# A change to a kernel

A Trainium2 kernel in raw Bass. Each change is traced through the code before it is run; then its result is given, and at the end why.

## The inputs

From the reference program:

~~~python
kernel_name = 'mk_xattn_ffn_d4_seqx_r8_1b00a1'
~~~

The reference program's inputs, by name, type and shape:

~~~text
x: float32 [32, 56, 128]
ctx_1024: float32 [32, 1500, 128]
mask_BxS2_ik0: int32 [32, 1500]
mask_BxS2_bk0: bool [32, 1500]
L0_xattn_Wq: float32 [128, 128]
L0_xattn_bq: float32 [128]
L0_xattn_Wk: float32 [128, 128]
L0_xattn_bk: float32 [128]
L0_ffn_gate_w: float32 [8, 128]
L0_ffn_gate_b: float32 [8]
L0_ffn_w1: float32 [8, 512, 128]
L0_ffn_b1: float32 [8, 512]
L0_ffn_w2: float32 [8, 128, 512]
L0_ffn_b2: float32 [8, 128]
L1_xattn_Wq: float32 [128, 128]
L1_xattn_bq: float32 [128]
L1_xattn_Wk: float32 [128, 128]
L1_xattn_bk: float32 [128]
L1_xattn_Wv: float32 [128, 128]
L1_xattn_bv: float32 [128]
L1_xattn_Wo: float32 [128, 128]
L1_xattn_bo: float32 [128]
L1_ffn_gate_w: float32 [128, 8]
L1_ffn_gate_b: float32 [8]
L1_ffn_w1: float32 [8, 128, 512]
L1_ffn_b1: float32 [8, 512]
L1_ffn_w2: float32 [8, 512, 128]
L1_ffn_b2: float32 [8, 128]
L2_xattn_w_q: float32 [128, 128]
L2_xattn_w_k: float32 [128, 128]
L2_xattn_w_v: float32 [128, 128]
L2_xattn_w_o: float32 [128, 128]
L2_ffn_w1: float32 [128, 512]
L2_ffn_b1: float32 [512]
L2_ffn_w2: float32 [512, 128]
L2_ffn_b2: float32 [128]
L3_xattn_ln_x_w: float32 [128]
L3_xattn_ln_x_b: float32 [128]
L3_xattn_ln_l_w: float32 [128]
L3_xattn_ln_l_b: float32 [128]
L3_xattn_Wq: float32 [128, 512]
L3_xattn_Wkv: float32 [128, 1024]
L3_xattn_q_scale: float32 [64]
L3_xattn_k_scale: float32 [64]
L3_xattn_Wo: float32 [512, 128]
L3_xattn_ln_o_w: float32 [128]
L3_xattn_ln_o_b: float32 [128]
L3_ffn_gate_w: float32 [2, 128]
L3_ffn_w1: float32 [2, 128, 512]
L3_ffn_b1: float32 [2, 512]
L3_ffn_w2: float32 [2, 512, 128]
L3_ffn_b2: float32 [2, 128]
L3_ffn_sw1: float32 [128, 512]
L3_ffn_sb1: float32 [512]
L3_ffn_sw2: float32 [512, 128]
L3_ffn_sb2: float32 [128]
~~~

## The kernel

This version passes the check below. Parts that the changes do not touch are left out, as marked.

~~~python
from contextlib import ExitStack
import concourse.bass as bass
from concourse import mybir
F32 = mybir.dt.float32
F32R = mybir.dt.float32r
I32 = mybir.dt.int32
ALU = mybir.AluOpType
ACT = mybir.ActivationFunctionType
AX = mybir.AxisListType
B, SQ, D = 32, 56, 128
SK = 1500
KT = 12
# ... lines 13 to 16 left out
NKC = 3
# ... lines 18 to 22 left out
NG, HG = 2, 8
# ... lines 24 to 39 left out
def one_ahead(eng, first, step, last):
# ... lines 41 to 47 left out
    last(B - 1, 1, B // 2 - 1)
def following(u, i):
    return (1 - u, i) if u == 0 else (0, i + 1)
def nothing(b, u, i):
    pass
def wait(eng, sem, value):
    if not isinstance(value, int) or value > 0:
        eng.wait_ge(sem, value)
# ... lines 56 to 89 left out
def layer_norm(nc, s, name, src, dst, weight=None, bias=None, add_to=None):
    n0, scaled0 = s.norms * NCH, s.scaled_steps
    steps = 1 + (weight is not None) + (add_to is not None)
    s.norms += 1
    s.scaled_steps += steps * NCH
    with ExitStack() as ctx:
# ... lines 96 to 121 left out
        def _(dve):
# ... lines 123 to 126 left out
            for c in range(NCH):
# ... lines 128 to 132 left out
                if weight is not None:
# ... lines 134 to 136 left out
                if add_to is not None:
# ... lines 138 to 140 left out
def project(nc, s, pairs):
    n0 = s.products
    s.products += len(pairs) * NCH
    with nc.Block() as block:
# ... lines 145 to 155 left out
        def _(dve):
            n = 0
            for dst, w, src, bias, scale in pairs:
                for c in range(NCH):
                    dve.wait_ge(s.product_made, n0 + n + 1)
                    nc.vector.tensor_scalar(dst[:, c * CH:(c + 1) * CH], s.ps[0:w.shape[1], n % 8, 0:CH],
                                            0.0 if bias is None else bias, scale, ALU.add, ALU.mult)\
# ... lines 163 to 172 left out
def attention_one_head(nc, s, a):
    with ExitStack() as ctx:
        def sb(name, shape, dt=F32):
            return ctx.enter_context(nc.sbuf_tensor(f"a0_{name}", shape, dt))
        sems = []
        def sem(name):
            sems.append(ctx.enter_context(nc.semaphore(f"a0_{name}")))
# ... lines 180 to 221 left out
        def _(pool):
# ... lines 223 to 226 left out
            def step(b, u, i):
                take_queries(b + 1, *following(u, i))
            one_ahead(pool, take_queries, step, nothing)
        @block.tensor
        def _(pe):
# ... lines 232 to 270 left out
            def step(b, u, i):
                scores(b, u)
                score_rows(b + 1, 1 - u)
                if not (isinstance(b, int) and b == 0):
                    outputs(b - 1, 1 - u, i - 1 if u == 0 else i)
                turn_maxima(b + 1, 1 - u)
            def last(b, u, i):
# ... lines 278 to 280 left out
            one_ahead(pe, first, step, last)
# ... lines 282 to 291 left out
        def _(dve):
# ... lines 293 to 328 left out
            def step(b, u, i):
                later = not (isinstance(b, int) and b == 0)
                round_keys(b + 1, *following(u, i))
                if later:
                    sums(b - 1, 1 - u)
                maxima(b + 1, 1 - u)
                if later:
                    outputs(b - 1)
                shifts(b + 1, 1 - u)
            def last(b, u, i):
# ... lines 339 to 342 left out
            one_ahead(dve, first, step, last)
        batches.close()
        clear(nc, sems)
def mixture(nc, s, a, layer, norm, top2):
    with ExitStack() as ctx:
        def sb(name, shape, dt=F32):
            return ctx.enter_context(nc.sbuf_tensor(f"{layer}f_{name}", shape, dt))
        sems = []
        def sem(name):
            sems.append(ctx.enter_context(nc.semaphore(f"{layer}f_{name}")))
# ... lines 353 to 379 left out
        with nc.Block() as block:
# ... lines 381 to 409 left out
            def _(dve):
# ... lines 411 to 424 left out
                def choose(values, chosen):
                    chain(nc.vector.tensor_reduce(row_max[:, :], values[:, :, :], AX.X, ALU.max))
                    chain(nc.vector.tensor_tensor(eq[:, :, :], values[:, :, :], bcast(row_max[:, :], E, 2), ALU.is_equal))
# ... lines 428 to 520 left out
def attention_16_heads(nc, s, a, layer, masked, biased):
    with ExitStack() as ctx:
        def sb(name, shape, dt=F32):
            return ctx.enter_context(nc.sbuf_tensor(f"{layer}a_{name}", shape, dt))
        def sem(name):
            return ctx.enter_context(nc.semaphore(f"{layer}a_{name}"))
# ... lines 527 to 548 left out
        inv = sb("inv", [D, 4 * SQ])
        if masked:
            mask_i = sb("mask_i", [D, SK], I32)
            mask_n = [sb(f"mask_n{u}", [KP, KT], I32) for u in range(2)]
            neg_row, valid_row = sb("neg_row", [D, SK]), sb("valid_row", [D, SK])
            neg_col = sb("neg_col", [KP, 2, KT])
            carrier = sb("carrier", [1, RT * NKC])
        prep_loaded, zeroed, cut, prep = sem("prep_loaded"), sem("zeroed"), sem("cut"), sem("prep")
        with nc.Block() as block:
            @block.gpsimd
            def _(pool):
                nc.gpsimd.memset(wo_quad[:, :, :], 0.0).then_inc(zeroed, 1)
                nc.gpsimd.memset(bv_quad[:, :], 0.0).then_inc(zeroed, 1)
                nc.gpsimd.memset(bias[:, :], 0.0).then_inc(zeroed, 1)
                nc.gpsimd.memset(bias_q[:, :], 0.0).then_inc(zeroed, 1)
                nc.gpsimd.memset(bias_k[:, :], 0.0).then_inc(zeroed, 1)
                nc.gpsimd.memset(acc[:, :], 0.0).then_inc(zeroed, 1)
                for u in range(2):
                    nc.gpsimd.memset(v[u][:, :, :, DK:DK + 1], 1.0).then_inc(zeroed, 1)
                nc.gpsimd.memset(head_mask[:, :], 1.0).then_inc(zeroed, 1)
                pool.wait_ge(zeroed, 9)
                nc.gpsimd.affine_select(out=head_mask[:, :], in_=head_mask[:, :], compare_op=ALU.is_ge, fill=0.0,
                                        base=0, pattern=[[-DK, H16]], channel_multiplier=1).then_inc(cut, 1)
                pool.wait_ge(cut, 1)
                nc.gpsimd.affine_select(out=head_mask[:, :], in_=head_mask[:, :], compare_op=ALU.is_ge, fill=0.0,
                                        base=DK - 1, pattern=[[DK, H16]], channel_multiplier=-1).then_inc(cut, 1)
            @block.vector
            def _(dve):
                for g in range(NG):
                    for u in range(2):
                        nc.vector.tensor_copy(k_hi[g][u][GF:, :], s.ones[GF:GF + 2, 0:1].broadcast_to([2, SK]))\
                            .then_inc(prep, 1)
                dve.wait_ge(cut, 2)
                nc.vector.tensor_tensor(group_mask[:, :], head_mask[:, 0:HG], head_mask[:, HG:], ALU.add).then_inc(prep, 1)
                nc.vector.tensor_copy(sum_rows[:, :, :], bcast(s.ident[:, DK:D:32], 32, 2)).then_inc(prep, 1)
            @block.sync
            def _(sp):
                for twice in range(2):
                    for w, name in ((wq, "WqT"), (wk, "WkT")):
                        sp.dma_start(w[:, :, twice, :], a[f"{layer}_{name}"].rearrange("i (g f) -> i g f", g=NG))\
                            .then_inc(prep_loaded, 16)
                sp.dma_start(wv[:, :], a[f"{layer}_WvT"]).then_inc(prep_loaded, 16)
                sp.wait_ge(zeroed, 9)
                n = 5
                for j in range(4):
                    sp.dma_start(wo_quad[32 * j:32 * j + DK, :, :],
                                 a[f"{layer}_WoT"][j])\
                        .then_inc(prep_loaded, 16)
                    n += 1
                    if biased:
                        sp.dma_start(bv_quad[32 * j:32 * j + DK, :],
                                     a[f"{layer}_bv"][j])\
                            .then_inc(prep_loaded, 16)
                        n += 1
                if biased:
                    sp.dma_start(bias[:, :], a[f"{layer}_bo"]).then_inc(prep_loaded, 16)
                    n += 1
                    for column, name in ((bias_q, "bq"), (bias_k, "bk")):
                        for g in range(NG):
                            for twice in range(2):
                                sp.dma_start(column[twice * GF:(twice + 1) * GF, g:g + 1],
                                             a[f"{layer}_{name}"][g * GF:(g + 1) * GF]).then_inc(prep_loaded, 16)
                                n += 1
                sp.wait_ge(prep_loaded, 16 * n)
        project(nc, s, [(q[g], wq[:, g].rearrange("i r f -> i (r f)"), s.xn, bias_q[:, g:g + 1], float(DK) ** -0.5)
                        for g in range(NG)])
        loaded = [sem("even_loaded"), sem("odd_loaded")]
        (q_split, qd_made, masks_made, k_both_made, k_hi_made, k_lo_made, scratch_dve, scratch_act, k_rows,
         max_made, max_turned, max_split, row_moved, scores_made, probs_made, probs_used, acc_taken, sums_made,
         inverted, normed, products) = (
            sem(n) for n in ("q_split", "qd_made", "masks_made", "k_both_made", "k_hi_made", "k_lo_made", "scratch_dve", "scratch_act", "k_rows", "max_made", "max_turned", "max_split",
                             "row_moved", "scores_made", "probs_made", "probs_used", "acc_taken", "sums_made",
                             "inverted", "normed", "products"))
        NV = 3
        NK = NG * NKC
        ROWS = RT * NKC
        ND = NK + ROWS
        NL = 3 if masked else 1
        JT = RT // NG
        slots = [[] for t in range(KT)]
# ... lines 629 to 637 stand in the diff
        def emptied_by_dve(item):
            return len([kind for kind, n in order[:order.index(item) + 1] if kind != "values"])
# ... lines 640 to 650 stand in the diff
        batches = ExitStack()
        block = batches.enter_context(nc.Block())
        @block.sync
        def _(sp):
            def fetch(b, u):
                wait(sp, products, b * (NK + NV) - (NK + NV))
                sp.dma_start(ctx_T[u][:, :, :], a["ctx_T"][bass.ds(b, 1)].rearrange("a d (t p) -> (a d) t p", t=KT))\
                    .then_inc(loaded[u], 16)
                if masked:
                    wait(sp, masks_made, b * 3)
                    sp.dma_start(mask_i[:, :], a["mask_T"][bass.ds(b, 1)].broadcast_to([D, SK]))\
                        .then_inc(loaded[u], 16)
                    sp.dma_start(mask_n[u][:, :], a["mask_N"][bass.ds(b, 1)].rearrange("a (p t) -> (a p) t", t=KT))\
                        .then_inc(loaded[u], 16)
            def move_rows(b, u):
                sp.wait_ge(max_split, b * 2 + 2)
                wait(sp, scores_made, b * KT - KT)
                for k, part in enumerate((max_hi, max_lo)):
                    for g in range(NG):
                        sp.dma_start(q_shift[g][u][GF + k:GF + k + 1, :].bitcast(F32),
                                     part[g * (RT // 2):(g + 1) * (RT // 2), u, :].bitcast(F32)).then_inc(row_moved, 16)
            fetch(0, 0)
            fetch(1, 1)
            move_rows(0, 0)
            fetch(2, 0)
            move_rows(1, 1)
            fetch(3, 1)
            move_rows(2, 0)
            with sp.Fori(1, B // 2 - 1) as j:
                fetch(j * 2 + 2, 0)
                move_rows(j * 2 + 1, 1)
                fetch(j * 2 + 3, 1)
                move_rows(j * 2 + 2, 0)
            move_rows(B - 1, 1)
        @block.gpsimd
        def _(pool):
            def take_queries(b, u, g):
                for n, (part, dst) in enumerate(((q[g], q_both[g][u][:, :]), (q_lo[g], q_shift[g][u][0:GF, :]))):
                    rows = dst.shape[0]
                    nc.gpsimd.tensor_tensor(dst.rearrange("p (h q) -> p h q", h=HG),
                                            bcast(part[:, batch_of(b)], HG, 1), bcast(group_mask[0:rows, :], SQ, 2),
                                            ALU.mult).then_inc(qd_made, 1)
                    pool.wait_ge(qd_made, b * 4 + 2 * g + n + 1)
            def take_keys_lo(b, u, n):
                pool.wait_ge(k_both_made, b * NK + n + 1)
                lo = k_both[n % 2][u][GF:, n // 2 * KC:(n // 2 + 1) * KC]
                nc.gpsimd.tensor_tensor(lo, k_full[n % 2][GF:, :], lo.bitcast(F32), ALU.subtract).then_inc(k_lo_made, 1)
                pool.wait_ge(k_lo_made, b * NK + n + 1)
            def prepare(b, u, i):
                pool.wait_ge(q_split, 4 * NCH)
                wait(pool, scores_made, b * KT - KT)
                for n in range(NK):
                    take_keys_lo(b, u, n)
                    if n < NG:
                        take_queries(b, u, n)
            def step(b, u, i):
                prepare(b + 1, *following(u, i))
            one_ahead(pool, prepare, step, nothing)
        @block.tensor
        def _(pe):
            def keys_product(b, u, i, n):
                if n == 0:
                    pe.wait_ge(loaded[u], i * (16 * NL) + 16 * NL)
                wait_for_bank(pe, b, ("keys", n))
                k = n // 2
                nc.tensor.matmul(s.ps[:, bank(("keys", n)), 0:KC], wk[:, n % 2].rearrange("i r f -> i (r f)"),
                                 ctx_T[u][:, :, :].rearrange("d t p -> d (t p)")[:, k * KC:(k + 1) * KC],
                                 start=True, stop=True).then_inc(products, 1)
            def values_product(b, u, i, g):
                wait_for_bank(pe, b, ("values", g))
                for t in range(4):
                    mm = nc.tensor.matmul(s.ps[0:KP, bank(("values", g)), t * D:(t + 1) * D], ctx_T[u][:, 4 * g + t, :],
                                          wv[:, :], start=True, stop=True, skip_group_check=True)
                mm.then_inc(products, 1)
            def score_rows(b, u, i, n):
                t, k, g = rows_of(n)
                j = t % JT
                if j == 0:
                    pe.wait_ge(k_hi_made, b * NK + n // JT + 1)
                    pe.wait_ge(qd_made, b * 4 + 2 * g + 1)
                wait_for_bank(pe, b, ("rows", n))
                nc.tensor.matmul(s.ps[0:RW, bank(("rows", n)), 0:KC], q_both[g][u][0:GF, j * RW:(j + 1) * RW],
                                 k_hi[g][u][0:GF, k * KC:(k + 1) * KC], start=True, stop=True).then_inc(k_rows, 1)
            make = {"keys": keys_product, "values": values_product, "rows": score_rows}
            def turn(b, u):
                pe.wait_ge(max_made, b + 1)
                wait(pe, normed, b - 1)
                nc.tensor.transpose(s.ps[0:RT, 7, 0:RW], max_col[:, u, :], s.ident[0:RW, 0:RW]).then_inc(max_turned, 1)
            def values(b, u, t):
                pe.wait_ge(probs_made, b * KT + t + 1)
                if t == 0:
                    wait(pe, acc_taken, b * 4)
                for h in range(H16):
                    j, c = h % 4, h // 4
                    mm = nc.tensor.matmul(s.ps[32 * j:32 * j + DK + 1, 6, c * SQ:(c + 1) * SQ], v[u][:, t, h, :],
                                          probs[t % 2][:, h * SQ:(h + 1) * SQ], start=(t == 0 and c == 0),
                                          stop=(t == KT - 1), skip_group_check=True)
                mm.then_inc(probs_used, 1)
            def spread_sums(b, split):
                pe.wait_ge(acc_taken, b * 4 + 4)
                pe.wait_ge(max_split, split)
# ... lines 752 to 757 stand in the diff
                    ahead = [] if last else slots[t]
                    wait(pe, probs_made, b * KT + t - 1)
                    tile = slice(t * KP, (t + 1) * KP)
# ... lines 761 to 791 stand in the diff
        def _(act):
            def take_keys(b, u, n):
                act.wait_ge(scratch_dve, b * ND + emptied_by_dve(("keys", n)))
                wait(act, scores_made, b * KT - KT)
                cols = slice(n // 2 * KC, (n // 2 + 1) * KC)
                nc.scalar.activation(k_both[n % 2][u][:, cols], k_full[n % 2][:, :], ACT.Copy).then_inc(k_both_made, 1)
                nc.scalar.activation(k_hi[n % 2][u][0:GF, cols], k_full[n % 2][0:GF, :], ACT.Copy).then_inc(k_hi_made, 1)
            def take_values(b, u, g):
                if g == 0:
                    wait(act, probs_used, b * KT - KT)
                act.wait_ge(products, b * (NK + NV) + NK + g + 1)
                nc.scalar.activation(v[u][:, 4 * g:4 * g + 4, :, 0:DK],
                                     s.ps[0:KP, bank(("values", g)), :].rearrange("p (t h d) -> p t h d", t=4, h=H16),
                                     ACT.Copy).then_inc(scratch_act, 1)
            take = {"keys": take_keys, "values": take_values}
            def first(b, u, i):
                for kind, n in order:
                    if kind in take:
                        take[kind](b, u, n)
            def step(b, u, i, last=False):
                for t in range(KT):
                    act.wait_ge(scores_made, b * KT + t + 1)
                    wait(act, probs_used, b * KT + t - 1)
                    if masked and t == 0:
                        act.wait_ge(masks_made, b * 3 + 3)
                    nc.scalar.activation(probs[t % 2][:, :].rearrange("p (h c) -> p h c", h=2),
                                         s.ps[0:KP, 2 * (t % 2):2 * (t % 2) + 2, 0:HQ // 2], ACT.Exp,
                                         bias=neg_col[:, u, t:t + 1] if masked else 0.0).then_inc(probs_made, 1)
                    for kind, n in [] if last else slots[t]:
                        if kind in take:
                            take[kind](b + 1, 1 - u, n)
                act.wait_ge(probs_used, b * KT + KT)
                wait(act, normed, b)
                for j in range(4):
                    rows = slice(32 * j, 32 * j + DK + 1)
                    nc.scalar.activation(acc[rows, :], s.ps[rows, 6, 0:4 * SQ], ACT.Copy).then_inc(acc_taken, 1)
            def end(b, u, i):
                step(b, u, i, last=True)
            one_ahead(act, first, step, end)
        @block.vector
        def _(dve):
            for n in range(NG * NCH):
                g, c = n // NCH, n % NCH
                cols, rounded = slice(c * CH, (c + 1) * CH), q_both[c // 2][c % 2]
                if g:
                    dve.wait_ge(q_split, 2 * (n - NCH) + 2)
                nc.vector.tensor_copy(rounded[0:GF, :], q[g][0:GF, cols]).then_inc(q_split, 1)
                dve.wait_ge(q_split, 2 * n + 1)
                nc.vector.tensor_tensor(q_lo[g][:, cols], q[g][0:GF, cols], rounded[0:GF, :].bitcast(F32), ALU.subtract)\
                    .then_inc(q_split, 1)
            def empty_keys(b, n):
                g, cols = n % 2, slice(n // 2 * KC, (n // 2 + 1) * KC)
                product = s.ps[:, bank(("keys", n)), 0:KC]
                dve.wait_ge(products, b * (NK + NV) + n + 1)
                wait(dve, k_lo_made, b * NK + n - 1)
                wait(dve, k_hi_made, b * NK + n - 1)
                if masked:
                    nc.vector.scalar_tensor_tensor(k_full[n % 2][:, :], product, bias_k[:, g:g + 1], valid_row[:, cols],
                                                   ALU.add, ALU.mult).then_inc(scratch_dve, 1)
                else:
                    nc.vector.tensor_scalar(k_full[n % 2][:, :], product, bias_k[:, g:g + 1], None, ALU.add)\
                        .then_inc(scratch_dve, 1)
            def empty_rows(b, u, n):
                t, k, g = rows_of(n)
                scores, best = s.ps[0:RW, bank(("rows", n)), 0:KC], chunk_max[:, u, t, k:k + 1]
                dve.wait_ge(k_rows, b * ROWS + n + 1)
                if masked:
                    nc.vector.memset(carrier[:, n:n + 1], 0.0)
                    nc.vector.tensor_tensor_reduce(scores, scores, neg_row[0:RW, k * KC:(k + 1) * KC], 1.0, -3e38,
                                                   ALU.add, ALU.max, best).then_inc(scratch_dve, 1)
                else:
                    nc.vector.tensor_reduce(best, scores, AX.X, ALU.max).then_inc(scratch_dve, 1)
            def prepare(b, u, i, before=None):
                if masked:
                    dve.wait_ge(loaded[u], i * (16 * NL) + 16 * NL)
                    nc.vector.tensor_scalar(neg_row[:, :], mask_i[:, :], 0.0, MASKED, ALU.is_equal, ALU.mult)\
                        .then_inc(masks_made, 1)
                    nc.vector.tensor_scalar(valid_row[:, :], mask_i[:, :], 0.0, None, ALU.not_equal)\
                        .then_inc(masks_made, 1)
                    wait(dve, probs_made, b * KT - KT)
                    nc.vector.tensor_scalar(neg_col[:, u, :], mask_n[u][:, :], 0.0, MASKED, ALU.is_equal, ALU.mult)\
                        .then_inc(masks_made, 1)
                    dve.wait_ge(masks_made, b * 3 + 3)
                for kind, n in order:
                    if kind == "keys":
                        empty_keys(b, n)
                        if n == 2 and before is not None:
                            norm(before)
                    elif kind == "rows":
                        empty_rows(b, u, n)
                dve.wait_ge(scratch_dve, b * ND + ND)
                wait(dve, max_turned, b - 1)
                nc.vector.tensor_reduce(max_col[:, u, :], chunk_max[:, u, :, :], AX.X, ALU.max, negate=True)\
                    .then_inc(max_made, 1)
            def split(b, u):
                dve.wait_ge(max_turned, b + 1)
                wait(dve, row_moved, b * 64 - 64)
                nc.vector.tensor_copy(max_hi[:, u, :], s.ps[0:RT, 7, 0:RW]).then_inc(max_split, 1)
                dve.wait_ge(max_split, b * 2 + 1)
                nc.vector.tensor_tensor(max_lo[:, u, :], s.ps[0:RT, 7, 0:RW], max_hi[:, u, :].bitcast(F32), ALU.subtract)\
                    .then_inc(max_split, 1)
            def norm(b):
                dve.wait_ge(sums_made, b + 1)
                nc.vector.reciprocal(inv[:, :], s.ps[:, 7, 256:256 + 4 * SQ]).then_inc(inverted, 1)
                dve.wait_ge(inverted, b + 1)
                nc.vector.tensor_tensor(heads_out[:, :, batch_of(b)], acc[:, :].rearrange("p (c q) -> p c q", c=4),
                                        inv[:, :].rearrange("p (c q) -> p c q", c=4), ALU.mult).then_inc(normed, 1)
            def first(b, u, i):
                prepare(b, u, i)
                split(b, u)
            def step(b, u, i):
                prepare(b + 1, *following(u, i), before=None if isinstance(b, int) and b == 0 else b - 1)
                split(b + 1, 1 - u)
            def end(b, u, i):
                norm(b - 1)
                norm(b)
            one_ahead(dve, first, step, end)
        batches.close()
        output_projection(nc, s, layer, heads_out, wo_quad, bv_quad, bias[:, 0:1])
def output_projection(nc, s, name, heads_out, wo_quad, bv_quad, bias):
    with ExitStack() as ctx:
        biased, product_made, added = (ctx.enter_context(nc.semaphore(f"{name}_{n}"))
                                       for n in ("biased", "product_made", "added"))
        block = ctx.enter_context(nc.Block())
        @block.tensor
        def _(pe):
            for c in range(NCH):
                pe.wait_ge(biased, c + 1)
                for g in range(4):
                    mm = nc.tensor.matmul(s.ps[:, c, 0:CH], wo_quad[:, g, :], heads_out[:, g, c * CH:(c + 1) * CH],
                                          start=(g == 0), stop=(g == 3))
                mm.then_inc(product_made, 1)
        @block.gpsimd
        def _(pool):
            for c in range(NCH):
                cols = heads_out[:, :, c * CH:(c + 1) * CH]
                nc.gpsimd.tensor_tensor(cols, cols, bcast(bv_quad[:, :], CH, 2), ALU.add).then_inc(biased, 1)
        @block.vector
        def _(dve):
            for c in range(NCH):
                dve.wait_ge(product_made, c + 1)
                nc.vector.scalar_tensor_tensor(s.x_T[:, c * CH:(c + 1) * CH], s.ps[:, c, 0:CH], bias,
                                               s.x_T[:, c * CH:(c + 1) * CH], ALU.add, ALU.add).then_inc(added, 1)
def quantized(nc, s, a):
    with ExitStack() as ctx:
        def sb(name, shape, dt=F32):
            return ctx.enter_context(nc.sbuf_tensor(f"q2_{name}", shape, dt))
        def sem(name):
            return ctx.enter_context(nc.semaphore(f"q2_{name}"))
        w1, w2, b1, b2 = sb("w1", [D, HID]), sb("w2", [D, HT, D]), sb("b1", [D, HT]), sb("b2", [D, 1])
        quarter = sb("quarter", [D, 1])
        h, clamped, cell, y0, y1, hq = (sb(n, [D, HT, CH]) for n in ("h", "clamped", "cell", "y0", "y1", "hq"))
        out = sb("out", [D, CH])
        load(nc, s, [(w1[:, :], a["L2_w1"]), (w2[:, :, :].rearrange("p j o -> p (j o)"), a["L2_w2"]),
                           (b1[:, :], a["L2_b1"]), (b2[:, :], a["L2_b2"])])
        ready, hidden_made, scaled, step, cells, ends, sloped, out_made = (
            sem(n) for n in ("ready", "hidden_made", "scaled", "step", "cells", "ends", "sloped", "out_made"))
        start_at_one(nc, [scaled, step, out_made])
        STEPS = 12
        block = ctx.enter_context(nc.Block())
        @block.tensor
        def _(pe):
            with pe.Fori(0, NCH) as c:
                pe.wait_ge(scaled, 1 + c * HT)
                for j in range(HT):
                    nc.tensor.matmul(s.ps[:, j, 0:CH], w1[:, j * D:(j + 1) * D], s.xn[:, bass.ds(c * CH, CH)],
                                     start=True, stop=True).then_inc(hidden_made, 1)
                pe.wait_ge(step, 1 + c * STEPS + 9)
                for j in range(HT):
                    mm = nc.tensor.matmul(s.ps[:, 4, 0:CH], w2[:, j, :], hq[:, j, :], start=(j == 0), stop=(j == HT - 1))
# ... lines 962 to 1013 left out
def routed(nc, s, a):
    NE = 3
    with ExitStack() as ctx:
        def sb(name, shape, dt=F32):
            return ctx.enter_context(nc.sbuf_tensor(f"r3_{name}", shape, dt))
        def sem(name):
            return ctx.enter_context(nc.semaphore(f"r3_{name}"))
# ... lines 1021 to 1037 left out
        def _(pe):
            pe.wait_ge(ready, 2)
            with pe.Fori(0, NCH) as c:
# ... lines 1041 to 1047 left out
                order = [2, 0, 1]
                for n in range(NT + 2):
                    if n < NT:
                        e, j = order[n // HT], n % HT
# ... lines 1052 to 1060 left out
                    if n >= 2:
                        m = n - 2
                        pe.wait_ge(hidden_taken, 1 + c * NT + m + 1)
                        nc.tensor.matmul(s.ps[:, 4, 0:CH], w2[:, order[m // HT] * HT + m % HT, :], hidden[:, m % 4, :],
# ... lines 1065 to 1097 left out
def attention_latents(nc, s, a):
    with ExitStack() as ctx:
        def sb(name, shape, dt=F32):
            return ctx.enter_context(nc.sbuf_tensor(f"l3_{name}", shape, dt))
        def sem(name):
            return ctx.enter_context(nc.semaphore(f"l3_{name}"))
# ... lines 1104 to 1117 left out
        with ExitStack() as sub:
            def tmp(name, shape, dt=F32):
                return sub.enter_context(nc.sbuf_tensor(f"l3_{name}", shape, dt))
# ... lines 1121 to 1128 left out
            made, step, q_made, squared, norms_made, std, spread_made = (
                sub.enter_context(nc.semaphore(f"l3q_{n}")) for n in
# ... lines 1131 to 1218 left out
        NG = KT // 4
# ... lines 1220 to 1252 left out
        def rows(t):
# ... lines 1254 to 1256 left out
        def staged(eng, first, step, last):
# ... lines 1258 to 1264 left out
            last(B - 1, 1, B // 2 - 1)
# ... lines 1266 to 1277 left out
        def _(pool):
# ... lines 1279 to 1288 left out
            def subtract_maxima(b):
                pool.wait_ge(shift_made, b + 1)
                for t in range(T):
                    r = rows(t)
# ... lines 1293 to 1305 left out
            def last(b, u, i):
                subtract_maxima(b)
            staged(pool, first, step, last)
        @block.tensor
        def _(pe):
            def turn_context(b, u, g):
# ... lines 1312 to 1315 left out
                elif g < NG:
# ... lines 1317 to 1327 left out
            def key_product(b, u, t):
                if t == 0:
                    pe.wait_ge(xnT_made, b * NG + NG)
                elif t == 1:
# ... lines 1332 to 1334 left out
                nc.tensor.matmul(s.ps[0:rows(t), t % 2, 0:HID], xnT[u][:, t * KP:t * KP + rows(t)], wk[:, :],
# ... lines 1336 to 1344 left out
            def score_product(b, u, t):
# ... lines 1346 to 1348 left out
                nc.tensor.matmul(s.ps[0:rows(t), 2 + t % 2, 0:HQ3], xnT[u][:, t * KP:t * KP + rows(t)], G[:, :],
# ... lines 1350 to 1426 left out
            def last(b, u, i):
# ... lines 1428 to 1434 left out
            staged(pe, first, step, last)
        @block.scalar
        def _(act):
# ... lines 1438 to 1455 left out
            def square(b, t):
                act.wait_ge(k_made, b * T + t + 1)
                wait(act, reduced, b * T + t - 1)
                nc.scalar.activation(squares[0:rows(t), t % 2, :], s.ps[0:rows(t), t % 2, 0:HID], ACT.Square)\
# ... lines 1460 to 1470 left out
            def exp(b, t):
                act.wait_ge(shifted, b * T + t + 1)
                nc.scalar.activation(S[0:rows(t), t, :], S[0:rows(t), t, :], ACT.Exp).then_inc(exps_made, 1)
# ... lines 1474 to 1501 left out
            def last(b, u, i):
# ... lines 1503 to 1506 left out
            staged(act, first, step, last)
        @block.vector
        def _(dve):
# ... lines 1510 to 1535 left out
            def reduce_squares(b, t):
                if t == 0:
                    wait(dve, root_made, b)
                r = rows(t)
# ... lines 1540 to 1548 left out
            def scale_scores(b, u, t):
                r = rows(t)
# ... lines 1551 to 1561 left out
            def raise_top(b, t):
                r = rows(t)
# ... lines 1564 to 1644 left out
            def last(b, u, i):
# ... lines 1646 to 1651 left out
            staged(dve, first, step, last)
# ... lines 1653 to 1655 left out
def build(nc, a, out_T, phases=PHASES, only=False):
    with ExitStack() as ctx:
        def sb(name, shape, dt=F32):
            return ctx.enter_context(nc.sbuf_tensor(name, shape, dt))
        def sem(name):
            return ctx.enter_context(nc.semaphore(name))
# ... lines 1662 to 1743 left out
def kernel(**inputs):
# ... lines 1745 to 1749 left out
    a = {k: nc.dram_tensor(f"in_{k}", v.shape, mybir.dt.from_np(v.dtype), kind="ExternalInput").ap()
         for k, v in arrays.items()}
    out_T = nc.dram_tensor("out_T", [D, TOK], F32, kind="ExternalOutput").ap()
# ... lines 1753 to 1755 left out
~~~

## The check

Each version is built for the chip and then run in the instruction-level simulator with its race detector on. The run must end, and the outputs must be finite and agree with the reference within bounds. A version can fail by a data race, a semaphore race, a deadlock, NaN or inf, wrong values, a read of memory that it has not written, or a refusal by the build. The simulator fills memory that was never written with NaN and refuses most reads of bytes that still belong to an earlier tile.

## Change 1, to the kernel above

~~~diff
--- before.py
+++ after.py
@@ -629,9 +629,9 @@
         for n in range(NK):
             slots[n].append(("keys", n))
         for n in range(ROWS):
-            slots[3 + n // 3].append(("rows", n))
+            slots[2 + n // 3].append(("rows", n))
         for g in range(NV):
-            slots[NK + g].append(("values", g))
+            slots[KT - 3 + (g + 1) // 2].append(("values", g))
         order = [item for slot in slots for item in slot]
         def bank(item):
             return 4 + order.index(item) % 2
@@ -640,11 +640,13 @@
         def wait_for_bank(pe, b, item):
             k = order.index(item)
             if k < 2:
-                wait(pe, scratch_dve, b * ND)
-            elif order[k - 2][0] == "values":
-                pe.wait_ge(scratch_act, b * NV + order[k - 2][1] + 1)
+                b, before = b - 1, [other for other in order if bank(other) == bank(item)][-1]
             else:
-                pe.wait_ge(scratch_dve, b * ND + emptied_by_dve(order[k - 2]))
+                before = order[k - 2]
+            if before[0] == "values":
+                wait(pe, scratch_act, b * NV + before[1] + 1)
+            else:
+                wait(pe, scratch_dve, b * ND + emptied_by_dve(before))
         def rows_of(n):
             m, j = n // JT, n % JT
             return (m % NG) * JT + j, m // NG, m % NG
@@ -752,6 +754,7 @@
                 nc.tensor.matmul(s.ps[:, 7, 256:256 + 4 * SQ], sum_rows[:, :, :].rearrange("p j i -> p (j i)"),
                                  acc[:, :], start=True, stop=True).then_inc(sums_made, 1)
             def step(b, u, i, last=False):
+                later = not (isinstance(b, int) and b == 0)
                 pe.wait_ge(k_lo_made, b * NK + NK)
                 pe.wait_ge(qd_made, b * 4 + 4)
                 for t in range(KT):
@@ -761,31 +764,33 @@
                     for g in range(NG):
                         nc.tensor.matmul(s.ps[0:KP, 2 * (t % 2) + g, 0:GC], k_both[g][u][:, tile], q_both[g][u][:, :],
                                          start=True, stop=False)
+                    if t == 0 and later:
+                        values(b - 1, 1 - u, KT - 1)
+                    for kind, n in ahead[:1]:
+                        make[kind](b + 1, *following(u, i), n)
                     if t == 0:
-                        for kind, n in ahead[:2]:
-                            make[kind](b + 1, *following(u, i), n)
                         pe.wait_ge(row_moved, b * 64 + 64)
                     for g in range(NG):
                         mm = nc.tensor.matmul(s.ps[0:KP, 2 * (t % 2) + g, 0:GC], k_hi[g][u][:, tile], q_shift[g][u][:, :],
                                               start=False, stop=True)
                     mm.then_inc(scores_made, 1)
+                    for kind, n in ahead[1:2]:
+                        make[kind](b + 1, *following(u, i), n)
                     if t:
-                        for kind, n in ahead[:2]:
-                            make[kind](b + 1, *following(u, i), n)
                         values(b, u, t - 1)
                     for kind, n in ahead[2:]:
                         make[kind](b + 1, *following(u, i), n)
-                    if t == 2 and not (isinstance(b, int) and b == 0):
+                    if t == 2 and later:
                         spread_sums(b - 1, b * 2 + 2)
-                    if t == KT - 1 and not last:
+                    if t == KT - 2 and not last:
                         turn(b + 1, 1 - u)
-                values(b, u, KT - 1)
             def first(b, u, i):
                 for kind, n in order:
                     make[kind](b, u, i, n)
                 turn(b, u)
             def end(b, u, i):
                 step(b, u, i, last=True)
+                values(b, u, KT - 1)
                 spread_sums(b, b * 2 + 2)
             one_ahead(pe, first, step, end)
         @block.scalar
~~~

### Trace

1. The diff, hunk by hunk.
 - Slots: rows move from `3 + n // 3` to `2 + n // 3`; values move from slots 6, 7, 8 to `KT - 3 + (g + 1) // 2`. `order`, `bank` (4 or 5) and `emptied_by_dve` follow.
 - `wait_for_bank`: the case `k < 2` now looks at the previous batch's last item in the same bank, on `scratch_act` or `scratch_dve`.
 - `step`: adds `later`.
 - Tile loop: the last `values` of a batch moves to t == 0 of the next step (bank 6, `probs_used`). The items of `ahead` are split in three: the first before the second score pair, the second after it, the rest after `values`. `turn` moves from t = 11 to t = 10 (bank 7).
 - `end`: issues the final `values` itself.

2. Slots by hand. `NK = NG * NKC` = 6, NV = 3, KT = 12. Keys are appended first, so slot 0 = [k0], slot 1 = [k1], slot 2 = [k2, r0, r1, r2], slot 3 = [k3, r3, r4, r5], and so on. The line giving RT is left out; heads 16 times 56 queries and the later uses suggest RT = 8, hence ROWS = 24 and ND = 30. Rows then fill slots 2 to 9, v0 comes last in slot 9, and slot 10 = [v1, v2]. The order has 33 items: k0 0, k1 1, k2 2, r0 3, r1 4, r2 5, ..., r23 29, v0 30, v1 31, v2 32. The first six places do not depend on RT.

3. Does the new `k < 2` branch name the right predecessor? k0 is in bank 4, whose last user is v2 (index 32): the wait is `scratch_act` >= (b-1)*3+3. k1 is in bank 5, last user v1: (b-1)*3+2. For b = 0 these are 0 and -1, which `wait` skips. For b = 2 they are 6 and 5, the counts after batch 1's v2 and v1. ScalarE increments once per `take_values`, in g order, so the counts are right. v2 has v0 before it and waits for `scratch_act` b*3+1. Banks 4 and 5 are protected.

4. Do rows find their keys early enough? `score_rows` waits for `k_hi_made` at `b * NK + n // JT + 1` at the start of each JT group. With JT = 4, r0 needs k0 (slot 0), r4 in slot 3 needs k1, r8 in slot 4 needs k2, and r20 in slot 8 needs k5 from slot 5. Each key product precedes its rows on the PE queue.

5. The moved `values`. At step 1, t = 0, PE writes banks 0 and 1 after `probs_made` >= 11, then `values(0, 1, 11)`-style work waits for `probs_made` >= 12 (the buffer is `1 - u` = 0). ScalarE's exp 11 of batch 0 needs only `scores_made` 12 and `probs_used` 10, both produced in step 0. ScalarE then waits `probs_used` >= 12, which that moved call supplies, and copies `acc`. `values(1, u, 0)` at t = 1 waits `acc_taken` 4, so bank 6 is not overwritten while being read. No cycle arises here.

6. `turn` at t = 10. It waits `max_made` >= b+2, which needs all rows of batch b+1; the last, r23, is issued at t = 9. VectorE needs no later PE work for that except `norm`, which is where the next question lies.

7. Where does VectorE stand among these items? In `prepare(b + 1, ..., before=b - 1)` it walks `order`: k0, k1, k2, then `if n == 2 and before is not None: norm(before)`, and only then r0. `norm` begins with `dve.wait_ge(sums_made, b + 1)`. The only increment of `sums_made` is the matmul in `spread_sums`. PE calls it at `if t == 2 and later: spread_sums(b - 1, b * 2 + 2)`, printed after the loop over `ahead[2:]`. Before the change slot 2 held only k2; now three rows stand in it. Does a row in slot 2 need VectorE to get past `norm`?

8. Step b = 0: `before` is None, so VectorE empties all of batch 1 without `norm`, and PE's `later` is False. This step runs through.

9. Step b = 1, t = 0 and 1. k0 and k1 of batch 2 are issued with satisfied waits (`scratch_act` 6 and 5). VectorE's `prepare(2)` empties them: `scratch_dve` reaches 61, 62.

10. Step b = 1, t = 2; `ahead` = [k2, r0, r1, r2].
 - `ahead[:1]`: k2 (index 2) waits for k0 emptied, 61. Issued. VectorE empties it after `k_lo_made` and `k_hi_made` 13, giving 63.
 - VectorE enters `norm(0)` and waits `sums_made` >= 1. Its value is 0.
 - `ahead[1:2]`: r0 (index 3) waits for k1 emptied, 62. Issued; `k_rows` rises, but VectorE is in `norm`.
 - `values(1, u, 1)` needs exp 1, which ScalarE can do.
 - `ahead[2:]`: r1 (index 4) waits for k2 emptied, 63. Issued.
 - r2 (index 5): k = 5, so `before = order[3]`, r0. `emptied_by_dve` of r0 is 4, so the wait is `scratch_dve` >= 2*30 + 4 = 64. The value is 63.

11. Can anything else raise `scratch_dve` to 64? Only `empty_keys` and `empty_rows` on VectorE increment it, and the next one is `empty_rows` for r0, behind `norm(0)` on the same in-order queue. Can anything raise `sums_made`? Only `spread_sums(0, 4)`, which PE issues after r2. PE waits on VectorE and VectorE on PE: a closed cycle. The Trainium skill lets TensorE's queue pull only LDWEIGHTS ahead, with matmuls in program order, so no reordering rescues it. The cycle does not depend on RT, since another ND shifts both value and threshold alike.

12. Remaining places. `end` issues `values` before `spread_sums`, so the last batch's sums would include tile 11. `spread_sums(b - 1)` at t = 2 follows the moved `values` and waits `acc_taken`, which is sound. Neither is reached past step 1.

13. Weighing. No race showed in banks 4 to 7 up to the stop, and the build has no printed reason to refuse. The cycle at step 1, t = 2 holds on every schedule: r2 waits for r0 to be emptied, VectorE waits in `norm(0)`, and `spread_sums(0, 4)` stands behind r2. The forecast is that the run stops there in a deadlock.

Verdict before the run: it deadlocks (chance of passing: 3 in 100).

### Result

The version deadlocked.

~~~text
DeadlockException: Deadlock detected!
simulate(): machine quiescent with 19 timeline(s) still parked — deadlock:
  core 0 I-1966: parked on SemWait { wait: SyncWait { sync_type: semaphore, id: 162, ant_name: Some("L1a_max_split"), wait_mode: sem_ge_imm, wait_value: Some(6), wait_reg: None }, receive_overhead_ns: 0 }
  core 0 I-2134: parked on SemWait { wait: SyncWait { sync_type: semaphore, id: 154, ant_name: Some("L1a_k_both_made"), wait_mode: sem_ge_imm, wait_value: Some(16), wait_reg: None }, receive_overhead_ns: 35 }
  core 0 I-2831: parked on SemWait { wait: SyncWait { sync_type: semaphore, id: 157, ant_name: Some("L1a_scratch_dve"), wait_mode: sem_ge_imm, wait_value: Some(64), wait_reg: None }, receive_overhead_ns: 29 }
  core 0 I-4896: parked on SemWait { wait: SyncWait { sync_type: semaphore, id: 164, ant_name: Some("L1a_scores_made"), wait_mode: sem_ge_imm, wait_value: Some(16), wait_reg: None }, receive_overhead_ns: 4 }
  core 0 I-5598: parked on SemWait { wait: SyncWait { sync_type: semaphore, id: 168, ant_name: Some("L1a_sums_made"), wait_mode: sem_ge_imm, wait_value: Some(1), wait_reg: None }, receive_overhead_ns: 7 }
[cut]
~~~

## Trying a fix

Steps 10 and 11 hold. I-2831 is r2's wait for `L1a_scratch_dve` 64, and I-5598 is `norm(0)` waiting for `L1a_sums_made` 1. The repair must issue `spread_sums` before r2; placing it after `values` keeps the new slots and VectorE's order.

~~~diff
--- before.py
+++ after.py
@@ -779,8 +779,8 @@
                     if t:
                         values(b, u, t - 1)
+                    if t == 2 and later:
+                        spread_sums(b - 1, b * 2 + 2)
                     for kind, n in ahead[2:]:
                         make[kind](b + 1, *following(u, i), n)
-                    if t == 2 and later:
-                        spread_sums(b - 1, b * 2 + 2)
                     if t == KT - 2 and not last:
                         turn(b + 1, 1 - u)
~~~

At t = 2 only k2 and r0 precede `spread_sums`; their bank waits need k0 and k1, emptied before `norm`. Its `acc_taken` count follows the values issued at t = 0, and its `max_split` count precedes `row_moved`. Then `norm` ends and r0 is emptied for r2. Bank 7 keeps its waits through `normed` and `max_made`. The remaining risk is a later fault, hidden so far, in the moved values or `turn`; their counts recount soundly. Chance of passing: 88 in 100.

The patched version passed the check.

The pass confirms that issuing `spread_sums` before r1 and r2 cures the deadlock; the patched version was not run on a chip. All of the change's slots stay, but r1 and r2 now stand behind `spread_sums`. "The repair must issue `spread_sums` before r2" is too strong: VectorE could instead call `norm(before)` only after emptying r0, which would let r2 pass its bank wait.

## Why change 1 failed

The rule comes from the code: VectorE and PE run their instruction streams in order, so a wait must not stand in front of work that its own satisfaction needs, directly or through a wait on the other engine.

In the passing kernel slot 2 held only k2 and rows began in slot 3, so PE reached `spread_sums` without needing VectorE to pass `norm`.

A chip would hang likewise (not run); the Trainium skill's TensorE page keeps matmuls in program order.

The trace in hindsight. Steps 7 to 11 decided it: `norm` standing before r0, the wait of 64 against 63, and no other increment of `scratch_dve` or `sums_made` within reach. The message prints both waits; it does not print the 63.

Step 5 has one slip: "`values(0, 1, 11)`-style work". In step b = 1, u is 1, so the call `values(b - 1, 1 - u, KT - 1)` is `values(0, 0, 11)`, as the same sentence's "buffer is `1 - u` = 0" says. Nothing rests on it.

Step 2 inferred RT = 8, since the line that gives it is left out. The printed 64 settles it: 2*ND + 4 = 64 gives ND = 30, ROWS = 24, RT = 8. The recounted slots, banks and thresholds of steps 2 to 4, 6, 9 and 10 agree with the code. The patched version's pass fits steps 5, 6 and 12, which found no further cycle.

To carry over. When work items move to earlier slots on one engine, replay every other engine that walks the same order, and check that no wait placed by item number now precedes the emptying that lets the first engine reach the matching increment.
